# A change to a kernel

A Trainium2 kernel in raw Bass. Each change is traced through the code before it is run; then its result is given, and at the end why.

## The inputs

From the reference program:

~~~python
kernel_name = 'mk_adj_resnorm_d4_adj_r2_f2ff0d'
~~~

The reference program's inputs, by name, type and shape:

~~~text
x: float32 [8, 1024, 128]
adj: float32 [1024, 1024]
L0_gnn_Wg0: float32 [128, 128]
L0_gnn_bg0: float32 [128]
L0_gnn_Wg1: float32 [128, 128]
L0_gnn_bg1: float32 [128]
L0_gnn_Wih: float32 [4, 512, 128]
L0_gnn_Whh: float32 [4, 512, 128]
L0_gnn_bih: float32 [4, 512]
L0_gnn_bhh: float32 [4, 512]
L1_gnn_w1_loop: float32 [128, 128]
L1_gnn_w1_neigh: float32 [128, 128]
L1_gnn_b1: float32 [128]
L1_gnn_w2_loop: float32 [128, 128]
L1_gnn_w2_neigh: float32 [128, 128]
L1_gnn_b2: float32 [128]
L2_gnn_W1: float32 [256, 128]
L2_gnn_b1: float32 [256]
L2_gnn_g1: float32 [256]
L2_gnn_be1: float32 [256]
L2_gnn_W2: float32 [128, 256]
L2_gnn_b2: float32 [128]
L2_gnn_g2: float32 [128]
L2_gnn_be2: float32 [128]
L3_gnn_W: float32 [128, 128]
L3_gnn_a: float32 [256, 1]
~~~

## The kernel

This version passes the check below. Parts that the changes do not touch are left out, as marked.

~~~python
from contextlib import ExitStack
import concourse.bass as bass
from concourse import mybir
P = 128
B, T, D = 8, 1024, 128
NT = T // P
HALF = 512
SKIPS = 4
GATE_I, GATE_F, GATE_G, GATE_O = range(4)
HID = 256
NHC = HID // P
LN_EPS = 1e-5
# ... lines 13 to 21 left out
AX_X = mybir.AxisListType.X
def program(nc, x, adj, Wg0, bg0, Wg1, bg1, Wih, Whh, bih, bhh,
            w1_loop, w1_neigh, b1, w2_loop, w2_neigh, b2,
            W1, c1, g1, be1, W2, c2, g2, be2, W3, a3, out, upto=99):
    root = ExitStack()
    def sb(ctx, name, shape, dt=F32):
        return ctx.enter_context(nc.sbuf_tensor(name, shape, dt))
    def sbr(ctx, name, shape, dt=F32):
        return ctx.enter_context(nc.sbuf_tensor(name, shape, dt, side="right"))
    def sem(name):
        return root.enter_context(nc.semaphore(name))
    with root:
        PS = root.enter_context(nc.psum_tensor("PS", [P, 8, HALF], F32))
        ident = sb(root, "ident", [P, P])
# ... lines 36 to 48 left out
        cols = sb(root, "cols", [P, 32])
        dinv = sb(root, "dinv", [P, NT])
# ... lines 51 to 60 left out
        C_LSTM = 11
        NROWS = 11
        def col(n):
            return cols[:, n:n + 1]
        def bank2(n):
            return PS[:, n:n + 2, :].rearrange("p a b -> p (a b)")
        passed = sem("passed")
        def settle(eng):
            eng.sem_inc(passed, 1)
# ... lines 70 to 73 left out
        def adj_half(bank, lh, ll, h, stop=True, sources=range(NT)):
            cs = slice(h * HALF, (h + 1) * HALF)
            for st in sources:
                mm = passes(PS[:, bank + h, :], lh[:, st, :], ll[:, st, :], ATh[:, st, cs], ATl[:, st, cs],
                            st == 0, stop and st == NT - 1)
            return mm
        def times_adj(bank, lh, ll, last_terms=None):
            for h in range(2):
                cs = slice(h * HALF, (h + 1) * HALF)
                for st in range(NT):
                    mm = passes(PS[:, bank + h, :], lh[:, st, :], ll[:, st, :], ATh[:, st, cs], ATl[:, st, cs],
                                st == 0, st == NT - 1 and last_terms is None)
                if last_terms is not None:
                    mm = last_terms(bank, h, cs)
            return mm
        def node_major(bank, lh, ll, wh, wl, first=True):
            for st in range(NT):
                o = PS[:, bank + st // 4, (st % 4) * P:(st % 4 + 1) * P]
                mm = passes(o, lh[:, st * P:(st + 1) * P], ll[:, st * P:(st + 1) * P], wh, wl, first, True)
            return mm
        def transposes(bank, blocks):
            for n, block_ap in enumerate(blocks):
                mm = nc.tensor.transpose(PS[:, bank + n // 4, (n % 4) * P:(n % 4 + 1) * P], block_ap, ident[:, :])
            return mm
        dinv_row = sb(root, "dinv_row", [P, T])
        graph = ExitStack()
        ATh = sb(graph, "ATh", [P, NT, T], F32R)
        ATl = sb(graph, "ATl", [P, NT, T], F32R)
        lstm = ExitStack()
        WIh = sb(lstm, "WIh", [P, SKIPS, 4, P], F32R)
        WIl = sb(lstm, "WIl", [P, SKIPS, 4, P], F32R)
        WHh = sb(lstm, "WHh", [P, SKIPS - 1, 4, P], F32R)
        WHl = sb(lstm, "WHl", [P, SKIPS - 1, 4, P], F32R)
        s0 = ExitStack()
        B0 = sb(s0, "B0", [P, T])
        bg1r = sb(s0, "bg1r", [P, HALF], F32R)
        onesr = sb(s0, "onesr", [P, P], F32R)
        s1 = ExitStack()
        NAT = sb(s1, "NAT", [P, NT, T])
        ones = sb(s1, "ones", [P, P])
        STG = sb(s1, "STG", [P, 7, D])
        W1s = sb(s1, "W1s", [P, NHC, P])
        W2s = sb(s1, "W2s", [P, HID])
        a_rows = sb(s1, "a_rows", [P, 2, P])
        wa = sb(s1, "wa", [P, 2])
        bg0_rows = sb(s1, "bg0_rows", [P, D])
        bg0h = sb(s1, "bg0h", [P, D], F32R)
        bg0l = sb(s1, "bg0l", [P, D], F32R)
# ... lines 122 to 132 stand in the diff
        deg = sb(s1, "deg", [P, NT])
        diag = sb(s1, "diag", [P, NT, P])
        WIs = sb(s1, "WIs", [P, SKIPS * 4, P])
        WHs = sb(s1, "WHs", [P, (SKIPS - 1) * 4, P])
# ... lines 137 to 167 stand in the diff
                    act.dma_start(vecs[n:n + k, :], v.rearrange("(k p) -> k p", p=P)).then_inc(vec_in, 16)
# ... lines 169 to 182 stand in the diff
                nc.gpsimd.memset(ones[:, :], 1.0).then_inc(konst, 1)
                nc.gpsimd.memset(neg_half[:, :], -0.5).then_inc(konst, 1)
                nc.gpsimd.memset(bg1r[:, :].bitcast(F32), 0.0).then_inc(konst, 1)
                pool.wait_ge(konst, 4)
                nc.gpsimd.affine_select(out=ident[:, :], in_=ident[:, :], compare_op=ALU.not_equal, fill=1.0,
                                        base=0, pattern=[[-1, P]], channel_multiplier=1).then_inc(konst, 1)
                pool.wait_ge(konst, 5)
                nc.gpsimd.tensor_copy(identr[:, :], ident[:, :]).then_inc(konst, 1)
                nc.gpsimd.tensor_copy(onesr[:, :], ones[:, :]).then_inc(konst, 1)
                pool.wait_ge(pool0, 1)
                nc.gpsimd.tensor_tensor(dinv[:, :], deg[:, :], neg_half[:, :], ALU.pow).then_inc(pool0, 1)
            @block.vector
            def _(dve):
                count = [0]
                def done(ins):
# ... lines 198 to 206 stand in the diff
                done(nc.vector.tensor_copy(V4, bg1w))
# ... lines 208 to 217 stand in the diff
                done(nc.vector.tensor_copy(W3h[:, 0:D], STG[:, 6, :]))
                done(nc.vector.tensor_copy(W3h[:, D:D + 2], wa[:, :]))
                done(nc.vector.tensor_tensor(W3l[:, 0:D], STG[:, 6, :], W3h[:, 0:D].bitcast(F32), ALU.subtract))
                done(nc.vector.tensor_tensor(W3l[:, D:D + 2], wa[:, :], W3h[:, D:D + 2].bitcast(F32), ALU.subtract))
# ... lines 222 to 302 stand in the diff
                self.sem, self.n, self.unit, self.credit = sem(name), n, unit, credit
            def reach(self, eng, b, k):
                i, plus, mul = b if len(b) == 3 else (*b, 1)
                eng.wait_ge(self.sem, i * (mul * self.n * self.unit) + ((plus * self.n + k) * self.unit + self.credit))
        class Norm:
            def __init__(self, name, n, slot):
# ... lines 309 to 312 left out
            def done(self, eng, b, k):
                self.finished[k - 1].reach(eng, b, 1)
            def dve_stats(self, dve, b, k, rows):
                s = self.slot + k - 1
                settle(dve)
# ... lines 318 to 321 left out
                settle(dve)
# ... lines 323 to 325 left out
            def scale(self, eng, engine, b, k, rows, to):
                s = self.slot + k - 1
                self.rstd.reach(eng, b, k)
                if engine is nc.gpsimd:
                    settle(eng)
                for t in range(NT):
                    ins = engine.tensor_scalar(to[:, t, :], rows[:, t, :], MV[:, s, t, 0:1], RSTD[:, s, t:t + 1],
                                               ALU.subtract, ALU.mult)
                ins.then_inc(self.finished[k - 1].sem, 1)
            def act_scale(self, act, b, k, rows, to, signal, half):
# ... lines 336 to 338 left out
                for t in range(half * NT // 2, (half + 1) * NT // 2):
                    ins = nc.scalar.activation(to[:, t, :], rows[:, t, :], ACT.Identity,
                                               bias=SHIFT[:, s, t:t + 1], scale=RSTD[:, s, t:t + 1])
                ins.then_inc(signal, 1)
            def pool(self, pool, b, k, shifts=False):
                s = self.slot + k - 1
                self.var.reach(pool, b, k)
                settle(pool)
                if shifts:
                    nc.gpsimd.tensor_scalar(NM[:, s, :], MV[:, s, :, 0], -1.0, None, ALU.mult)
                nc.gpsimd.tensor_scalar(VE[:, s, :], MV[:, s, :, 1], LN_EPS, None, ALU.add).then_inc(self.eps.sem, 1)
                self.eps.reach(pool, b, k)
                nc.gpsimd.tensor_tensor(RSTD[:, s, :], VE[:, s, :], neg_half[:, :], ALU.pow).then_inc(self.rstd.sem, 1)
                if shifts:
                    self.rstd.reach(pool, b, k)
                    nc.gpsimd.tensor_tensor(SHIFT[:, s, :], NM[:, s, :], RSTD[:, s, :], ALU.mult).then_inc(self.shift.sem, 1)
        def flat(t):
            return t.rearrange("p a b -> p (a b)")
        def tiles(t):
            return t[:, :].rearrange("p (t d) -> p t d", t=NT)
        x1_dram = nc.dram_tensor("x1_dram", (B, P, NT * D), F32, kind="Internal").ap()
        fused = ExitStack()
        XL = sb(fused, "XL", [P, NT, D])
        N0h, N0l = (sb(fused, n, [P, NT, D], F32R) for n in ("N0h", "N0l"))
        F0h, F0l = (sb(fused, n, [P, T], F32R) for n in ("F0h", "F0l"))
        Z0 = sb(fused, "Z0", [P, T])
        HN = sb(fused, "HN", [P, TPAD])
# ... lines 366 to 368 left out
        Z1 = sb(fused, "Z1", [P, T])
        HT = sb(fused, "HT", [P, TPAD])
# ... lines 371 to 373 left out
        C, IG, TC, HS = (sb(fused, n, [P, HALF]) for n in ("C", "IG", "TC", "HS"))
        PT, PL = 4, 6
# ... lines 376 to 386 left out
        xl_in = Signal("xl_in", 1, 16)
# ... lines 388 to 392 left out
        px = Signal("lead_x", 1)
        pxh = Signal("lead_xh", 1)
# ... lines 395 to 410 left out
        def pe_lead_adj_x(pe, g, h):
# ... lines 412 to 415 left out
            mm = adj_half(PL, N0h, N0l, h)
            if h == 1:
                mm.then_inc(pl.sem, 1)
        def pe_lead_wg0(pe, g):
            dl.reach(pe, g, 1)
            for h in range(2):
                hs = slice(h * HALF, (h + 1) * HALF)
                mm = passes(PS[:, PL + h, :], Mh[:, 0, :], Ml[:, 0, :], F0h[:, hs], F0l[:, hs], True, True)
# ... lines 424 to 429 left out
        def pe_lead_adj(pe, g, h):
            if h == 0:
                dl.reach(pe, g, 4)
            mm = adj_half(PL, N0h, N0l, h)
# ... lines 434 to 445 left out
        def pe_trail_conv(pe, l, layer, first, last):
            for h in range(2):
# ... lines 448 to 452 left out
                if NT - 1 in sources:
                    hs = slice(h * HALF, (h + 1) * HALF)
                    mm = passes(PS[:, PT + h, :], Mh[:, 2 + 2 * layer, :], Ml[:, 2 + 2 * layer, :], F1h[:, hs], F1l[:, hs], False, True)
# ... lines 456 to 460 left out
        def pe_unit(pe, b, u):
# ... lines 462 to 467 left out
            for g in gates_of(k):
                mm = passes(PS[:, g, 0:n], WIh[:, p - 1, g], WIl[:, p - 1, g], XSh[:, c0:c0 + n], XSl[:, c0:c0 + n], True, k == 0)
# ... lines 470 to 550 left out
        def dve_inputs(dve, b, p, n):
            src = (HN if p == 1 else HT)[:, 0:p * n].rearrange("q (w k) -> q k w", k=p)
            hi, lo = (t[:, 0:p * n].rearrange("q (k w) -> q k w", k=p) for t in (XSh, XSl))
# ... lines 554 to 556 left out
        def dve_unit(dve, b, u, l):
            p, k, w0, n = UNITS[u]
            gi, gf, gg, go = (gates[g][:, 0:n] for g in (GATE_I, GATE_F, GATE_G, GATE_O))
            c, ig, tc, hs = (t[:, 0:n] for t in (C, IG, TC, HS))
# ... lines 561 to 572 left out
            if k == p - 1:
                m = min(n, T // p)
                dst = HT[:, w0:w0 + n] if p == 1 else HT[:, 0:m * p].rearrange("q (w k) -> q w k", k=p)[:, :, k]
                nc.vector.tensor_tensor(dst, go[:, 0:m], tc[:, 0:m], ALU.mult).then_inc(h_ok.sem, 1)
            else:
                nc.vector.tensor_tensor(hs, go, tc, ALU.mult).then_inc(h_ok.sem, 1)
                h_ok.reach(dve, b, u + 1)
                nc.vector.tensor_copy(HRh[:, 0:n], hs).then_inc(hr_h.sem, 1)
                hr_h.reach(dve, b, STATES_BEFORE[u] + 1)
                nc.vector.tensor_tensor(HRl[:, 0:n], hs, HRh[:, 0:n].bitcast(F32), ALU.subtract).then_inc(state_ok.sem, 1)
# ... lines 583 to 587 left out
        def dve_low(lo, full, hi):
            return nc.vector.tensor_tensor(lo, full, hi.bitcast(F32), ALU.subtract)
        def dve_fill(dve, u, g, l):
            if l and u == 0:
                xn_in.reach(dve, l, 1)
                pt.reach(dve, l, 1)
                nc.vector.tensor_tensor(flat(XN[:, :, :]), flat(XN[:, :, :]), bank2(PT), ALU.add).then_inc(dt_.sem, 1)
            if u == 1:
                if l:
                    dt_.reach(dve, l, 1)
                    norm.dve_stats(dve, l, 1, XN)
                if g:
                    al.reach(dve, g, 1)
                    dve_low(F0l[:, :], bank2(PL), F0h[:, :]).then_inc(dl.sem, 1)
                if l:
                    norm.scale(dve, nc.vector, l, 1, XN, XN)
            if u == 2:
                if g:
                    pl.reach(dve, g, 2)
                    nc.vector.tensor_tensor(Z0[:, :], bank2(PL), B0[:, :], ALU.add).then_inc(dl.sem, 1)
                if l:
                    at.reach(dve, l, 1)
                    dve_low(F1l[:, :], bank2(PT), F1h[:, :]).then_inc(dt_.sem, 1)
                if g:
                    al.reach(dve, g, 2)
                    nc.vector.scalar_tensor_tensor(out=F0l[:, :], in0=Z0[:, :], scalar=0.0, in1=F0h[:, :].bitcast(F32),
                                                   op0=ALU.max, op1=ALU.subtract).then_inc(dl.sem, 1)
            if u == 3:
                if l:
                    at.reach(dve, l, 2)
                    dve_low(flat(N1l[:, :, :]), bank2(PT), flat(N1h[:, :, :])).then_inc(dt_.sem, 1)
                if g:
                    al.reach(dve, g, 3)
                    dve_low(flat(N0l[:, :, :]), bank2(PL), flat(N0h[:, :, :])).then_inc(dl.sem, 1)
            if l and u == 4:
                at.reach(dve, l, 4)
                dve_low(F1l[:, :], Z1[:, :], F1h[:, :]).then_inc(dt_.sem, 1)
            if l and u == 6:
                at.reach(dve, l, 5)
                dve_low(flat(N1l[:, :, :]), bank2(PT), flat(N1h[:, :, :])).then_inc(dt_.sem, 1)
            if l and u == 10:
                pt.reach(dve, l, 7)
                nc.vector.scalar_tensor_tensor(out=Z1[:, :], in0=flat(XN[:, :, :]), scalar=1.5, in1=bank2(PT),
                                               op0=ALU.mult, op1=ALU.add).then_inc(y2.sem, 1)
                y2.reach(dve, l, 2)
                norm.dve_stats(dve, l, 2, tiles(Z1))
        norm = Norm("norm", 2, 0)
        with nc.Block() as block:
# ... lines 636 to 644 left out
                with pe.Fori(1, B - 1) as i:
                    batch((i, 0), (i, 1), (i, -1))
                batch((B - 1, 0), None, (B - 1, -1))
                for u in range(NU):
                    pe_fill(pe, u, None, (B - 1, 0))
            @block.scalar
# ... lines 651 to 656 stand in the diff
                        act_fill(act, u, g, l)
                for u in range(NU):
                    act_fill(act, u, (0, 0), None)
                batch((0, 0), (0, 1), None)
                with act.Fori(1, B - 1) as i:
                    batch((i, 0), (i, 1), (i, -1))
# ... lines 663 to 666 left out
            def _(dve):
                def next_inputs(b, g):
# ... lines 669 to 671 left out
                    dve_inputs(dve, g, 1, T)
                def batch(b, g, l):
                    for u in range(NU):
                        if g and u == NU - 1:
                            next_inputs(b, g)
                        dve_unit(dve, b, u, l)
                        if u in (1, 6):
                            dve_next_inputs(dve, b, u)
                        dve_fill(dve, u, g, l)
                        if u not in (1, 6):
# ... lines 682 to 687 stand in the diff
                batch((0, 0), (0, 1), None)
                with dve.Fori(1, B - 1) as i:
                    batch((i, 0), (i, 1), (i, -1))
# ... lines 691 to 696 stand in the diff
                    xl_in.reach(pool, g, 1)
                    if later(g, 0):
                        pl.reach(pool, (g[0], g[1] - 1), 4)
                    settle(pool)
                    nc.gpsimd.tensor_copy(flat(N0h[:, :, :]), flat(XL[:, :, :])).then_inc(pxh.sem, 1)
                    pxh.reach(pool, g, 1)
                    nc.gpsimd.tensor_tensor(flat(N0l[:, :, :]), flat(XL[:, :, :]), flat(N0h[:, :, :]).bitcast(F32),
# ... lines 704 to 710 stand in the diff
                norm.pool(pool, (0, 0), 2)
                with pool.Fori(2, B - 2) as i:
                    norm.pool(pool, (i, -1), 1)
                    second_scale((i, -2))
                    split_x((i, 2))
                    norm.pool(pool, (i, -1), 2)
                for l in range(B - 3, B):
# ... lines 718 to 724 stand in the diff
                    sp.dma_start(XL[:, :, :], x[g].rearrange("(t p) d -> p t d", p=P)).then_inc(xl_in.sem, 16)
                def load_trail(l):
                    sp.dma_start(XN[:, :, :], x[l].rearrange("(t p) d -> p t d", p=P)).then_inc(xn_in.sem, 16)
                def store(l, at_):
                    norm.done(sp, l, 2)
                    sp.dma_start(x1_dram[at_], Z1[:, :]).then_inc(x1_out.sem, 16)
                load_lead(0)
                load_trail(0)
                for g in range(2):
                    px.reach(sp, (g, 0), 1)
                    load_lead(g + 1)
                with sp.Fori(0, B - 3) as l:
                    px.reach(sp, (l, 2), 1)
# ... lines 738 to 763 left out
        PENT = sbr(late, "PENT", [P, NT, T], BF16)
        l2 = ExitStack()
        HP1 = sb(l2, "HP1", [P, B, T])
# ... lines 767 to 769 left out
        Ah, Al = (sb(l2a, n, [P, T], F32R) for n in ("Ah", "Al"))
        ZZ = sb(l2a, "ZZ", [P, T])
# ... lines 772 to 777 left out
        w1_ok = Signal("w1_ok", NHC)
# ... lines 779 to 795 left out
        with nc.Block() as block:
            @block.sync
            def _(sp):
                def load(b, s):
                    sp.dma_start(flat(X2[s][:, :, :]), x1_dram[index(b)]).then_inc(x2_in[s], 16)
# ... lines 801 to 826 left out
            def _(dve):
# ... lines 828 to 845 left out
                def y_low(b, s):
                    y_hi.reach(dve, b, 1)
                    for t in range(NT):
                        ins = nc.vector.scalar_tensor_tensor(out=Yl[s][:, t, :], in0=X2[s][:, t, :], scalar=dinv[:, t:t + 1],
# ... lines 850 to 868 left out
            def _(pe):
                def agg(b, s, h):
                    if h == 0:
                        y_lo.reach(pe, b, 1)
                    mm = adj_half(2 * s, Yh[s], Yl[s], h)
                    if h == 1:
                        mm.then_inc(agg_ok.sem, 1)
                def body(b, s, more):
# ... lines 877 to 880 left out
                    for c in range(NHC):
                        for h in range(2):
                            hs = slice(h * HALF, (h + 1) * HALF)
                            mm = passes(PS[:, 4 + 2 * c + h, :], W1Th[:, c, :], W1Tl[:, c, :], Ah[:, hs], Al[:, hs], True, True)
# ... lines 885 to 899 left out
        def batch_norm_params(block, groups, base_dve, base_pool):
            @block.vector
            def _(dve):
                n = [base_dve]
                def done(ins):
                    n[0] += 1
                    ins.then_inc(bn_dve, 1)
                    dve.wait_ge(bn_dve, n[0])
# ... lines 908 to 934 left out
        with nc.Block() as block:
# ... lines 936 to 995 left out
            def _(pe):
                def products(b):
                    for s in range(2):
                        if later(b[:2], 0):
                            y3_ok.reach(pe, ahead(b, -1), s + 1)
                        for c in range(NHC):
                            rl.reach(pe, b, NHC * s + c + 1)
                            mm = passes(PS[:, s, :], W2Th[:, c, :], W2Tl[:, c, :], Rh[s][:, c, :], Rl[s][:, c, :], c == 0, c == NHC - 1)
# ... lines 1004 to 1023 left out
        RRT = sb(l3, "RRT", [2 * NT, P])
        NTT, NV = 2, 4
        TT = [sb(l3, f"tt{k}", [P, T]) for k in range(NTT)]
        V = [sb(l3, f"v{k}", [P, T]) for k in range(NV)]
# ... lines 1028 to 1042 left out
        rr_pe, rrt_ok = Signal("rr_pe", 1), Signal("rrt_ok", 1)
# ... lines 1044 to 1052 left out
        front_norm, back_norm = Norm("front", 1, 0), Norm("back", 1, 1)
        ones2 = sb(l3, "ones2", [P, NT, 1])
        PARTS = ((0, 2, 3), (2, 3, 2))
        def att(t):
            return PS[:, t // 3, (t % 3) * (D + 1):(t % 3 + 1) * (D + 1)]
# ... lines 1058 to 1074 left out
        with nc.Block() as block:
            @block.sync
            def _(sp):
                def step(q, c, m, f, k, o):
                    if o:
# ... lines 1080 to 1082 left out
                        settle(sp)
                    if k:
                        sp.dma_start(flat(XR[:, :, :]), x3_dram[index(k)]).then_inc(xr_in.sem, 16)
                    if f:
                        x3_ok.reach(sp, f, 2)
                        sp.dma_start(x3_dram[index(f)], flat(X3[:, :, :])).then_inc(x3_out.sem, 16)
                    if m:
                        rrt_ok.reach(sp, m, 1)
                        sp.dma_start(rows_dram[index(m)], RRT[:, :]).then_inc(rows_out.sem, 16)
                        rows_out.reach(sp, m, 1)
                        settle(sp)
# ... lines 1094 to 1101 stand in the diff
            @block.scalar
            def _(act):
                nc.scalar.preload_act_table(ACT.Exp)
                def exps(b, j):
                    m_ok.reach(act, b, j + 1)
                    nc.scalar.activation(V[j % NV][:, :], V[j % NV][:, :], ACT.Exp).then_inc(e_ok.sem, 1)
                def step(q, c, m, f, k, o):
                    if f and q == 0:
                        settle(act)
                        nc.scalar.activation(Z3[:, :], HW[:, index(f), 0:T], ACT.Identity, bias=bnp[:, 2, 4:5], scale=bnp[:, 2, 3:4]).then_inc(z_ok.sem, 1)
                    if k and q == 3:
                        att_pe.reach(act, k, NT)
                        for b0, b1, n in PARTS:
                            t0, t1 = 3 * b0, 3 * b0 + n * (b1 - b0)
                            nc.scalar.activation(flat(ATT[:, t0:t1, :]).rearrange("p (b n) -> p b n", b=b1 - b0),
                                                 PS[:, b0:b1, 0:n * (D + 1)], ACT.Copy).then_inc(att_ok.sem, 1)
                    if c:
                        if q == 0:
                            rb_in.reach(act, c, 1)
                        v_ok.reach(act, c, q - NTT + 1)
# ... lines 1122 to 1130 stand in the diff
                        exps(c, q - 2)
                    if o and q in (1, 2):
# ... lines 1133 to 1138 stand in the diff
                    if f and q == 7:
                        wh_pe.reach(act, f, 1)
                        settle(act)
                        for b0, b1, n in PARTS:
                            t0, t1 = 3 * b0, 3 * b0 + n * (b1 - b0)
                            nc.scalar.activation(HW[:, index(f), t0 * (D + 2):t1 * (D + 2)].rearrange("p (b n) -> p b n", b=b1 - b0),
                                                 PS[:, 5 + b0:5 + b1, 0:n * (D + 2)], ACT.Copy).then_inc(wh_ok.sem, 1)
                act.sem_inc(att_ok.sem, att_ok.credit)
                turns(act, step)
# ... lines 1148 to 1158 stand in the diff
                        nc.gpsimd.tensor_copy(tiles_of(m)[:, :, D:D + 1], ones2[:, :, :]).then_inc(ones_ok.sem, 1)
                    if k and q == 7:
                        back_norm.pool(pool, k, 1, shifts=True)
                nc.gpsimd.memset(ones2[:, :, :], 1.0).then_inc(ones2_ok, 1)
                pool.wait_ge(ones2_ok, 1)
                turns(pool, step)
            @block.vector
            def _(dve):
                MAXIMA = (0, 1, 1, 3, 5, 7, 8, 8, 8)
                def step(q, c, m, f, k, o):
                    if c:
                        att_pe.reach(dve, c, q - NV + 1)
                        tt_ok.reach(dve, c, q + 1)
                        nc.vector.scalar_tensor_tensor(out=V[q % NV][:, :], in0=RB[:, index(c), 0:T], scalar=S2C[:, index(c), 0, q:q + 1],
                                                       in1=TT[q % NTT][:, :], op0=ALU.add, op1=ALU.max).then_inc(v_ok.sem, 1)
                    if f and q == 5:
                        f_hi.reach(dve, f, 1)
                        nc.vector.tensor_tensor(F3l[:, :], bank2(5), F3h[:, :].bitcast(F32), ALU.subtract).then_inc(f_lo.sem, 1)
                    if m:
                        if q == 0:
                            s2_pe.reach(dve, m, 1)
                        for t in range(MAXIMA[q], MAXIMA[q + 1]):
                            settle(dve)
                            nc.vector.tensor_tensor_reduce(junk3[:, :], PENN[:, t, :], bank2(3), 1.0, 2 * BLOCKED,
                                                           ALU.add, ALU.max, MX[:, t:t + 1]).then_inc(mx.sem, 1)
                            mx.reach(dve, m, t + 1)
                        if q == 5:
                            wh_ok.reach(dve, m, 2)
                            settle(dve)
                            s1, s2 = tiles_of(m)[:, :, D], tiles_of(m)[:, :, D + 1]
                            nc.vector.tensor_tensor(MX[:, :], MX[:, :], s1, ALU.add).then_inc(small.sem, 1)
                            nc.vector.tensor_copy(S2C[:, index(m), 0, :], s2).then_inc(small.sem, 1)
                            small.reach(dve, m, 2)
                            nc.vector.scalar_tensor_tensor(out=MX[:, :], in0=MX[:, :], scalar=ALPHA, in1=MX[:, :],
                                                           op0=ALU.mult, op1=ALU.max).then_inc(small.sem, 1)
                            nc.vector.tensor_scalar(S2C[:, index(m), 1, :], s2, ALPHA, None, ALU.mult).then_inc(small.sem, 1)
                            small.reach(dve, m, 4)
                            nc.vector.tensor_tensor(RR[:, 0:NT], s1, MX[:, :], ALU.subtract).then_inc(small.sem, 1)
                            nc.vector.scalar_tensor_tensor(out=RR[:, NT:2 * NT], in0=s1, scalar=ALPHA, in1=MX[:, :],
                                                           op0=ALU.mult, op1=ALU.subtract).then_inc(small.sem, 1)
                            small.reach(dve, m, 6)
                    if f and q == 0:
                        x3_in.reach(dve, f, 1)
                        zt_ok.reach(dve, f, 1)
                        nc.vector.tensor_tensor(flat(X3[:, :, :]), flat(X3[:, :, :]), bank2(5), ALU.add).then_inc(y_ok.sem, 1)
                    if f and q == 1:
                        y_ok.reach(dve, f, 1)
                        front_norm.dve_stats(dve, f, 1, X3)
                    if k and q == 6:
                        att_ok.reach(dve, k, 2)
                        settle(dve)
# ... lines 1210 to 1212 left out
                        for t in range(NT):
                            ins = nc.vector.scalar_tensor_tensor(out=XR[:, t, :], in0=ATT[:, t, 0:D], scalar=REC[:, t:t + 1], in1=XR[:, t, :],
# ... lines 1215 to 1222 left out
            def _(pe):
                def sums(b, j):
# ... lines 1225 to 1228 left out
                    for t in range(NT):
                        mm = nc.tensor.matmul(att(t), V[j % NV][:, t * P:(t + 1) * P], wh(b, j),
                                              start=(j == 0 and t % 3 == 0), stop=(j == NT - 1), skip_group_check=True)
                    mm.then_inc(att_pe.sem, 1)
                def step(q, c, m, f, k, o):
# ... lines 1234 to 1248 left out
                    if f and q == 6:
                        f_lo.reach(pe, f, 1)
                        for h in range(2):
                            hs = slice(h * HALF, (h + 1) * HALF)
                            mm = passes(PS[:, 3 + h, :], A2h[:, 1, :], A2l[:, 1, :], F3h[:, hs], F3l[:, hs], True, True)
# ... lines 1254 to 1256 left out
                        for t in range(NT):
                            ts = slice(t * P, (t + 1) * P)
                            mm = passes(PS[:, 5 + t // 3, (t % 3) * (D + 2):(t % 3 + 1) * (D + 2)], F3h[:, ts], F3l[:, ts], W3h[:, :], W3l[:, :], True, True)
# ... lines 1260 to 1283 left out
~~~

## The check

Each version is built for the chip and then run in the instruction-level simulator with its race detector on. The run must end, and the outputs must be finite and agree with the reference within bounds. A version can fail by a data race, a semaphore race, a deadlock, NaN or inf, wrong values, a read of memory that it has not written, or a refusal by the build. The simulator fills memory that was never written with NaN and refuses most reads of bytes that still belong to an earlier tile.

## Change 1, to the kernel above

~~~diff
--- before.py
+++ after.py
@@ -122,11 +122,11 @@
         bg1s = sb(s1, "bg1s", [1, D])
         bg1hs = sb(s1, "bg1hs", [1, D], F32R)
         bg1lo = sb(s1, "bg1lo", [1, HALF], F32R)
-        bg1t = sb(s1, "bg1t", [1, D])
         vecs = sb(s1, "vecs", [16, P])
         lb = sb(s1, "lb", [16, P])
         lb2 = sb(s1, "lb2", [16, P])
         junk = sb(s1, "junk", [P, P])
+        ajunk = sb(s1, "ajunk", [P, T])
         rsum = sb(s1, "rsum", [P, NT])
         csum = sb(s1, "csum", [P, NT, 2])
         dsum = sb(s1, "dsum", [P, NT])
@@ -137,31 +137,37 @@
         NI, NH = SKIPS, SKIPS - 1
         lw_t, lw_hi, lw_lo = (sem(n) for n in ("lw_t", "lw_hi", "lw_lo"))
         adj_in = [sem(f"adj_in{n}") for n in range(NT)]
-        mats_in, vec_in, lw_in, konst, dve0, act0, pe0, pool0, moved, diagonals = (
-            sem(n) for n in ("mats_in", "vec_in", "lw_in", "konst", "dve0", "act0", "pe0", "pool0", "moved", "diagonals"))
+        mats_in, bg0_in, vec_in, lw_in, konst, dve0, pool0, moved, diagonals = (
+            sem(n) for n in ("mats_in", "bg0_in", "vec_in", "lw_in", "konst", "dve0", "pool0", "moved", "diagonals"))
+        adj_t, adj_hi, adj_lo, col_sum, row_sum = (sem(n) for n in ("adj_t", "adj_hi", "adj_lo", "col_sum", "row_sum"))
+        bg0_ok, squares_t, b0_t, row_t = (sem(n) for n in ("bg0_ok", "squares_t", "b0_t", "row_t"))
+        LW_BANKS = (0, 1, 4, 5, 6, 7, 0)
         def row(v):
             return v.rearrange("(a n) -> a n", a=1)
+        def adj_block(n):
+            return n % NT, n // NT
         with nc.Block() as block:
             @block.sync
             def _(sp):
                 for n in range(NT):
                     sp.dma_start(NAT[:, n, :], adj[n * P:(n + 1) * P, :]).then_inc(adj_in[n], 16)
+                    if n == 3:
+                        sp.dma_start(bg0_rows[:, :], row(bg0).broadcast_to([P, D])).then_inc(bg0_in, 16)
                 sp.dma_start(WIs[:, :, :], Wih.rearrange("s (g p) d -> p (s g) d", p=P)).then_inc(lw_in, 16)
                 sp.dma_start(WHs[:, :, :], Whh[1:SKIPS].rearrange("s (g p) d -> p (s g) d", p=P)).then_inc(lw_in, 16)
+                for n, w in enumerate((Wg0, Wg1, w1_loop, w1_neigh, w2_loop, w2_neigh, W3)):
+                    sp.dma_start(STG[:, n, :], w).then_inc(mats_in, 16)
+                sp.dma_start(W1s[:, :, :], W1.rearrange("(c p) d -> p c d", p=P)).then_inc(mats_in, 16)
+                sp.dma_start(W2s[:, :], W2).then_inc(mats_in, 16)
+                for n in range(2):
+                    sp.dma_start(a_rows[:, n, :], a3[n * P:(n + 1) * P, :].rearrange("o u -> u o").broadcast_to([P, P])).then_inc(mats_in, 16)
+                sp.dma_start(bg1s[:, :], row(bg1)).then_inc(mats_in, 16)
                 sp.wait_ge(dve0, 3)
                 sp.wait_ge(konst, 7)
                 sp.dma_start(bg1r[1:2, :].bitcast(F32), bg1lo[:, :].bitcast(F32)).then_inc(moved, 16)
                 sp.wait_ge(moved, 16)
             @block.scalar
             def _(act):
-                for n, w in enumerate((Wg0, Wg1, w1_loop, w1_neigh, w2_loop, w2_neigh, W3)):
-                    act.dma_start(STG[:, n, :], w).then_inc(mats_in, 16)
-                act.dma_start(W1s[:, :, :], W1.rearrange("(c p) d -> p c d", p=P)).then_inc(mats_in, 16)
-                act.dma_start(W2s[:, :], W2).then_inc(mats_in, 16)
-                act.dma_start(bg0_rows[:, :], row(bg0).broadcast_to([P, D])).then_inc(mats_in, 16)
-                for n in range(2):
-                    act.dma_start(a_rows[:, n, :], a3[n * P:(n + 1) * P, :].rearrange("o u -> u o").broadcast_to([P, P])).then_inc(mats_in, 16)
-                act.dma_start(bg1s[:, :], row(bg1)).then_inc(mats_in, 16)
                 n = 0
                 for v in (b1, b2, c1, g1, be1, c2, g2, be2):
                     k = v.shape[0] // P
@@ -169,14 +175,26 @@
                     n += k
                 act.dma_start(lb[:, :], bih.rearrange("s (g p) -> (s g) p", p=P)).then_inc(vec_in, 16)
                 act.dma_start(lb2[:, :], bhh.rearrange("s (g p) -> (s g) p", p=P)).then_inc(vec_in, 16)
+                sums = 0
+                for h in range(2):
+                    for n in range(4 * h, 4 * h + 4):
+                        act.wait_ge(adj_in[n], 16)
+                        if n:
+                            act.wait_ge(row_sum, n)
+                        nc.scalar.activation(ajunk[:, :], NAT[:, n, :], ACT.Copy, accum_out=rsum[:, n:n + 1]).then_inc(row_sum, 1)
+                    act.wait_ge(row_sum, 4 * h + 4)
+                    for n in range(NT * h, NT * h + NT):
+                        act.wait_ge(adj_t, n + 1)
+                        st, _ = adj_block(n)
+                        nc.scalar.activation(ATh[:, st, h * HALF:(h + 1) * HALF], PS[:, n % 8, :], ACT.Copy).then_inc(adj_hi, 1)
+                        if n:
+                            act.wait_ge(col_sum, n)
+                        nc.scalar.activation(ajunk[:, 0:HALF], PS[:, n % 8, :], ACT.Copy, accum_out=csum[:, st, h:h + 1]).then_inc(col_sum, 1)
+                act.wait_ge(col_sum, 2 * NT)
                 for n in range(NI + NH):
                     act.wait_ge(lw_t, n + 1)
                     hi = WIh[:, n] if n < NI else WHh[:, n - NI]
-                    nc.scalar.activation(hi.rearrange("p g o -> p (g o)"), PS[:, n, :], ACT.Copy).then_inc(lw_hi, 1)
-                for n in range(2 * NT):
-                    act.wait_ge(pe0, n + 1)
-                    st, h = n // 2, n % 2
-                    nc.scalar.activation(ATh[:, st, h * HALF:(h + 1) * HALF], PS[:, n % 8, :], ACT.Copy).then_inc(act0, 1)
+                    nc.scalar.activation(hi.rearrange("p g o -> p (g o)"), PS[:, LW_BANKS[n], :], ACT.Copy).then_inc(lw_hi, 1)
             @block.gpsimd
             def _(pool):
                 nc.gpsimd.memset(ident[:, :], 0.0).then_inc(konst, 1)
@@ -198,9 +216,21 @@
                     count[0] += 1
                     ins.then_inc(dve0, 1)
                     dve.wait_ge(dve0, count[0])
-                dve.wait_ge(mats_in, 16 * 13)
+                def adj_low(n):
+                    dve.wait_ge(adj_hi, n + 1)
+                    st, h = adj_block(n)
+                    hs = slice(h * HALF, (h + 1) * HALF)
+                    nc.vector.tensor_tensor(ATl[:, st, hs], PS[:, n % 8, :], ATh[:, st, hs].bitcast(F32), ALU.subtract).then_inc(adj_lo, 1)
+                dve.wait_ge(konst, 7)
+                dve.wait_ge(bg0_in, 16)
+                nc.vector.tensor_copy(bg0h[:, :], bg0_rows[:, :]).then_inc(bg0_ok, 1)
+                dve.wait_ge(bg0_ok, 1)
+                nc.vector.tensor_tensor(bg0l[:, :], bg0_rows[:, :], bg0h[:, :].bitcast(F32), ALU.subtract).then_inc(bg0_ok, 1)
+                for n in range(2 * NT):
+                    adj_low(n)
+                dve.wait_ge(adj_lo, 2 * NT)
+                dve.wait_ge(mats_in, 16 * 12)
                 dve.wait_ge(vec_in, 16 * 10)
-                dve.wait_ge(konst, 7)
                 V4 = bg1r[0:1, :].rearrange("p (r d) -> p r d", r=4)
                 bg1w = bg1s[:, :].rearrange("p (r d) -> p r d", r=1).broadcast_to([1, 4, D])
                 done(nc.vector.tensor_copy(bg1hs[:, :], bg1s[:, :]))
@@ -208,10 +238,26 @@
                 done(nc.vector.tensor_tensor(bg1lo[:, :].rearrange("p (r d) -> p r d", r=4), bg1w,
                                              V4.bitcast(F32), ALU.subtract))
                 done(nc.vector.tensor_tensor(lb[:, :], lb[:, :], lb2[:, :], ALU.add))
+                for n in range(NI + NH):
+                    dve.wait_ge(lw_hi, n + 1)
+                    hi, lo = (WIh[:, n], WIl[:, n]) if n < NI else (WHh[:, n - NI], WHl[:, n - NI])
+                    nc.vector.tensor_tensor(lo.rearrange("p g o -> p (g o)"), PS[:, LW_BANKS[n], :],
+                                            hi.rearrange("p g o -> p (g o)").bitcast(F32), ALU.subtract).then_inc(lw_lo, 1)
+                for n in range(NT):
+                    done(nc.vector.tensor_tensor_reduce(junk[:, :], NAT[:, n, n * P:(n + 1) * P], ident[:, :], 1.0, 0.0,
+                                                        ALU.mult, ALU.add, dsum[:, n:n + 1]))
+                dve.wait_ge(row_sum, NT)
+                dve.wait_ge(col_sum, 2 * NT)
+                done(nc.vector.tensor_tensor(deg[:, :], rsum[:, :], csum[:, :, 0], ALU.add))
+                done(nc.vector.tensor_tensor(deg[:, :], deg[:, :], csum[:, :, 1], ALU.add))
+                done(nc.vector.scalar_tensor_tensor(out=deg[:, :], in0=deg[:, :], scalar=1.0, in1=dsum[:, :],
+                                                    op0=ALU.add, op1=ALU.subtract))
+                nc.vector.tensor_copy(junk[:, 0:NT], deg[:, :]).then_inc(pool0, 1)
                 done(nc.vector.tensor_copy(Mh[:, :, :], STG[:, 0:MATS, :]))
                 done(nc.vector.tensor_tensor(Ml[:, :, :], STG[:, 0:MATS, :], Mh[:, :, :].bitcast(F32), ALU.subtract))
-                done(nc.vector.tensor_copy(bg0h[:, :], bg0_rows[:, :]))
-                done(nc.vector.tensor_tensor(bg0l[:, :], bg0_rows[:, :], bg0h[:, :].bitcast(F32), ALU.subtract))
+                dve.wait_ge(pool0, 2)
+                for n in range(NT):
+                    nc.vector.tensor_scalar(diag[:, n, :], ident[:, :], dinv[:, n:n + 1], None, ALU.mult).then_inc(diagonals, 1)
                 for n in range(2):
                     done(nc.vector.tensor_tensor_reduce(junk[:, :], STG[:, 6, :], a_rows[:, n, :], 1.0, 0.0,
                                                         ALU.mult, ALU.add, wa[:, n:n + 1]))
@@ -222,81 +268,65 @@
                 for n in range(2):
                     done(nc.vector.tensor_scalar(A2h[:, n, :], ones[:, :], W3h[:, D + n:D + n + 1].bitcast(F32), None, ALU.mult))
                     done(nc.vector.tensor_scalar(A2l[:, n, :], ones[:, :], W3l[:, D + n:D + n + 1].bitcast(F32), None, ALU.mult))
-                for n in range(NI + NH):
-                    dve.wait_ge(lw_hi, n + 1)
-                    hi, lo = (WIh[:, n], WIl[:, n]) if n < NI else (WHh[:, n - NI], WHl[:, n - NI])
-                    nc.vector.tensor_tensor(lo.rearrange("p g o -> p (g o)"), PS[:, n, :],
-                                            hi.rearrange("p g o -> p (g o)").bitcast(F32), ALU.subtract).then_inc(lw_lo, 1)
-                for n in range(2 * NT):
-                    dve.wait_ge(act0, n + 1)
-                    st, h = n // 2, n % 2
-                    hs = slice(h * HALF, (h + 1) * HALF)
-                    nc.vector.tensor_tensor(ATl[:, st, hs], PS[:, n % 8, :], ATh[:, st, hs].bitcast(F32), ALU.subtract).then_inc(dve0, 1)
-                    nc.vector.tensor_reduce(csum[:, st, h:h + 1], PS[:, n % 8, :], AX_X, ALU.add).then_inc(dve0, 1)
-                count[0] += 4 * NT
-                for n in range(NT):
-                    nc.vector.tensor_reduce(rsum[:, n:n + 1], NAT[:, n, :], AX_X, ALU.add).then_inc(dve0, 1)
-                    count[0] += 1
-                    done(nc.vector.tensor_tensor_reduce(junk[:, :], NAT[:, n, n * P:(n + 1) * P], ident[:, :], 1.0, 0.0,
-                                                        ALU.mult, ALU.add, dsum[:, n:n + 1]))
-                dve.wait_ge(dve0, count[0])
-                done(nc.vector.tensor_tensor(deg[:, :], rsum[:, :], csum[:, :, 0], ALU.add))
-                done(nc.vector.tensor_tensor(deg[:, :], deg[:, :], csum[:, :, 1], ALU.add))
-                done(nc.vector.scalar_tensor_tensor(out=deg[:, :], in0=deg[:, :], scalar=1.0, in1=dsum[:, :],
-                                                    op0=ALU.add, op1=ALU.subtract))
-                nc.vector.tensor_copy(junk[:, 0:NT], deg[:, :]).then_inc(pool0, 1)
-                dve.wait_ge(pe0, 2 * NT + 1)
-                sq = PS[:, 0, :].rearrange("p (c d) -> p c d", c=4)
+                dve.wait_ge(squares_t, 1)
+                sq = PS[:, 1, :].rearrange("p (c d) -> p c d", c=4)
                 done(nc.vector.tensor_copy(W1Th[:, :, :], sq[:, 0:2, :]))
                 done(nc.vector.tensor_tensor(W1Tl[:, :, :], sq[:, 0:2, :], W1Th[:, :, :].bitcast(F32), ALU.subtract))
                 done(nc.vector.tensor_copy(W2Th[:, :, :], sq[:, 2:4, :]))
                 done(nc.vector.tensor_tensor(W2Tl[:, :, :], sq[:, 2:4, :], W2Th[:, :, :].bitcast(F32), ALU.subtract))
-                done(nc.vector.tensor_copy(cols[:, 0:NROWS], PS[:, 1, 0:NROWS]))
-                done(nc.vector.tensor_copy(cols[:, C_LSTM:C_LSTM + 16], PS[:, 1, 16:32]))
+                done(nc.vector.tensor_copy(cols[:, 0:NROWS], PS[:, 4, 0:NROWS]))
+                done(nc.vector.tensor_copy(cols[:, C_LSTM:C_LSTM + 16], PS[:, 4, 16:32]))
                 done(nc.vector.tensor_scalar(col(C_B2), col(C_B2), 0.5, None, ALU.mult))
-                dve.wait_ge(pe0, 2 * NT + 2)
-                done(nc.vector.tensor_copy(B0[:, :], bank2(2)))
-                dve.wait_ge(pool0, 2)
-                for n in range(NT):
-                    nc.vector.tensor_scalar(diag[:, n, :], ident[:, :], dinv[:, n:n + 1], None, ALU.mult).then_inc(diagonals, 1)
-                dve.wait_ge(pe0, 2 * NT + 3)
-                nc.vector.tensor_copy(dinv_row[:, :], bank2(4)).then_inc(dve0, 1)
+                dve.wait_ge(b0_t, 1)
+                nc.vector.tensor_copy(B0[:, :], bank2(2)).then_inc(dve0, 1)
+                dve.wait_ge(row_t, 1)
+                nc.vector.tensor_copy(dinv_row[:, :], bank2(5)).then_inc(dve0, 1)
+                dve.wait_ge(dve0, count[0] + 2)
             @block.tensor
             def _(pe):
-                pe.wait_ge(konst, 7)
-                pe.wait_ge(lw_in, 32)
-                for n in range(NI + NH):
+                def weights(n):
                     for k in range(4):
                         src = WIs[:, 4 * n + k, :] if n < NI else WHs[:, 4 * (n - NI) + k, :]
-                        mm = nc.tensor.transpose(PS[:, n, k * P:(k + 1) * P], src, ident[:, :])
+                        mm = nc.tensor.transpose(PS[:, LW_BANKS[n], k * P:(k + 1) * P], src, ident[:, :])
                     mm.then_inc(lw_t, 1)
-                for n in range(NT):
-                    pe.wait_ge(adj_in[n], 16)
+                pe.wait_ge(konst, 7)
                 for n in range(2 * NT):
-                    st, h = n // 2, n % 2
-                    if n < NI + NH:
-                        pe.wait_ge(lw_lo, n + 1)
+                    st, h = adj_block(n)
+                    if st == 0:
+                        for k in range(4):
+                            pe.wait_ge(adj_in[4 * h + k], 16)
                     if n >= 8:
-                        pe.wait_ge(dve0, 18 + 2 * (n - 8) + 2)
+                        pe.wait_ge(col_sum, n - 8 + 1)
+                        pe.wait_ge(adj_lo, n - 8 + 1)
                     for k in range(4):
                         mm = nc.tensor.transpose(PS[:, n % 8, k * P:(k + 1) * P],
                                                  NAT[:, 4 * h + k, st * P:(st + 1) * P], ident[:, :])
-                    mm.then_inc(pe0, 1)
-                pe.wait_ge(dve0, 18 + 4 * NT)
-                for c in range(NHC):
-                    nc.tensor.transpose(PS[:, 0, c * P:(c + 1) * P], W1s[:, c, :], ident[:, :])
-                    nc.tensor.transpose(PS[:, 0, (2 + c) * P:(3 + c) * P], W2s[:, c * P:(c + 1) * P], ident[:, :])
-                nc.tensor.transpose(PS[:, 1, 0:NROWS], vecs[0:NROWS, :], ident[0:NROWS, 0:NROWS])
-                nc.tensor.transpose(PS[:, 1, 16:32], lb[:, :], ident[0:16, 0:16]).then_inc(pe0, 1)
+                    mm.then_inc(adj_t, 1)
+                pe.wait_ge(lw_in, 32)
+                pe.wait_ge(adj_lo, 2 * NT)
+                pe.wait_ge(col_sum, 2 * NT)
+                for n in range(NI + NH - 1):
+                    weights(n)
+                pe.wait_ge(bg0_ok, 2)
                 for h in range(2):
                     hs = slice(h * HALF, (h + 1) * HALF)
                     for st in range(NT):
                         mm = passes(PS[:, 2 + h, :], bg0h[:, :], bg0l[:, :], ATh[:, st, hs], ATl[:, st, hs], st == 0, st == NT - 1)
-                mm.then_inc(pe0, 1)
+                mm.then_inc(b0_t, 1)
+                pe.wait_ge(lw_lo, 1)
+                weights(NI + NH - 1)
+                pe.wait_ge(lw_lo, NI + NH - 1)
+                pe.wait_ge(mats_in, 16 * 12)
+                pe.wait_ge(dve0, 4)
+                for c in range(NHC):
+                    nc.tensor.transpose(PS[:, 1, c * P:(c + 1) * P], W1s[:, c, :], ident[:, :])
+                    nc.tensor.transpose(PS[:, 1, (2 + c) * P:(3 + c) * P], W2s[:, c * P:(c + 1) * P], ident[:, :])
+                nc.tensor.transpose(PS[:, 4, 0:NROWS], vecs[0:NROWS, :], ident[0:NROWS, 0:NROWS])
+                nc.tensor.transpose(PS[:, 4, 16:32], lb[:, :], ident[0:16, 0:16]).then_inc(squares_t, 1)
                 pe.wait_ge(diagonals, NT)
                 for h in range(2):
-                    mm = nc.tensor.matmul(PS[:, 4 + h, :], ones[:, :], diag[:, 4 * h:4 * h + 4, :], start=True, stop=True)
-                mm.then_inc(pe0, 1)
+                    mm = nc.tensor.matmul(PS[:, 5 + h, :], ones[:, :], diag[:, 4 * h:4 * h + 4, :], start=True, stop=True)
+                mm.then_inc(row_t, 1)
         s1.close()
         class Signal:
             def __init__(self, name, n, unit=1, credit=0):
@@ -651,6 +681,8 @@
             def _(act):
                 nc.scalar.preload_act_table(ACT.Sigmoid)
                 act.sem_inc(x1_out.sem, 16)
+                xl_in.reach(act, (0, 0), 1)
+                nc.scalar.activation(flat(N0h[:, :, :]), flat(XL[:, :, :]), ACT.Copy).then_inc(pxh.sem, 1)
                 def batch(b, g, l):
                     for u in range(NU):
                         act_unit(act, b, u)
@@ -682,6 +714,8 @@
                             dve_next_inputs(dve, b, u)
                 nc.vector.memset(HT[:, T:TPAD], 0.0)
                 dve.sem_inc(y2.sem, 1)
+                pxh.reach(dve, (0, 0), 1)
+                dve_low(flat(N0l[:, :, :]), flat(XL[:, :, :]), flat(N0h[:, :, :])).then_inc(px.sem, 1)
                 for u in range(NU):
                     dve_fill(dve, u, (0, 0), None)
                 next_inputs(None, (0, 0))
@@ -691,6 +725,7 @@
                 batch((B - 1, 0), None, (B - 1, -1))
                 for u in range(NU):
                     dve_fill(dve, u, None, (B - 1, 0))
+                norm.scale(dve, nc.vector, (B - 1, 0), 2, tiles(Z1), tiles(Z1))
             @block.gpsimd
             def _(pool):
                 def split_x(g):
@@ -704,7 +739,7 @@
                                             ALU.subtract).then_inc(px.sem, 1)
                 def second_scale(l):
                     norm.scale(pool, nc.gpsimd, l, 2, tiles(Z1), tiles(Z1))
-                for g in range(3):
+                for g in range(1, 3):
                     split_x((g, 0))
                 norm.pool(pool, (0, 0), 1)
                 split_x((3, 0))
@@ -718,7 +753,6 @@
                     norm.pool(pool, (l, 0), 1)
                     second_scale((l - 1, 0))
                     norm.pool(pool, (l, 0), 2)
-                second_scale((B - 1, 0))
             @block.sync
             def _(sp):
                 def load_lead(g):
@@ -1094,8 +1128,8 @@
                         sp.dma_start(RB[:, index(m), :], rows_dram[index(m)].rearrange("(o t) p -> o (t p)", o=1).broadcast_to([P, 2 * T])).then_inc(rb_in.sem, 16)
                     if f and not (isinstance(f[0], int) and f[0] + f[1] == B - 1):
                         x3_out.reach(sp, f, 1)
+                        settle(sp)
                         x3t_ok.reach(sp, f, 1)
-                        settle(sp)
                         sp.dma_start(flat(X3[:, :, :]), x1_dram[index(ahead(f, 1))]).then_inc(x3_in.sem, 16)
                 sp.dma_start(flat(X3[:, :, :]), x1_dram[0]).then_inc(x3_in.sem, 16)
                 turns(sp, step, n=1, last=B - 3)
@@ -1122,9 +1156,6 @@
                         settle(act)
                         nc.scalar.activation(TT[q % NTT][:, :], RB[:, index(c), T:2 * T], ACT.Identity,
                                              bias=S2C[:, index(c), 1, q:q + 1]).then_inc(tt_ok.sem, 1)
-                    if m and q == 6:
-                        rr_pe.reach(act, m, 1)
-                        nc.scalar.activation(RRT[:, :], PS[0:2 * NT, 7, 0:P], ACT.Copy).then_inc(rrt_ok.sem, 1)
                     if q < 2 and k:
                         exps(k, NT - 2 + q)
                     if q >= 2 and c:
@@ -1133,6 +1164,9 @@
                         back_norm.act_scale(act, o, 1, XR, XR, res_ok.sem, q - 1)
                     if f and q in (3, 4):
                         front_norm.act_scale(act, f, 1, X3, X3, x3_ok.sem, q - 3)
+                    if m and q == 6:
+                        rr_pe.reach(act, m, 1)
+                        nc.scalar.activation(RRT[:, :], PS[0:2 * NT, 7, 0:P], ACT.Copy).then_inc(rrt_ok.sem, 1)
                     if f and q == 5:
                         x3t_ok.reach(act, f, 1)
                         nc.scalar.activation(F3h[:, :], bank2(5), ACT.Copy).then_inc(f_hi.sem, 1)
@@ -1148,11 +1182,11 @@
             @block.gpsimd
             def _(pool):
                 def step(q, c, m, f, k, o):
-                    if f and q == 2:
-                        front_norm.pool(pool, f, 1, shifts=True)
                     if c:
                         v_ok.reach(pool, c, q + 1)
                         nc.gpsimd.tensor_tensor(V[q % NV][:, :], V[q % NV][:, :], PENT[:, q, :], ALU.add).then_inc(m_ok.sem, 1)
+                    if f and q == 2:
+                        front_norm.pool(pool, f, 1, shifts=True)
                     if m and q == 6:
                         small.reach(pool, m, 6)
                         settle(pool)
~~~

### Trace

1. The diff in order.
- s1 buffers: `bg1t` goes, `ajunk` [P, T] comes.
- Semaphores: `act0` and `pe0` go. `bg0_in`, `adj_t`, `adj_hi`, `adj_lo`, `col_sum`, `row_sum`, `bg0_ok`, `squares_t`, `b0_t`, `row_t` come. `LW_BANKS` and `adj_block` are new.
- SP: takes the weight loads from ACT; `bg0_rows` goes on its own semaphore.
- ACT: row and column sums with `accum_out`, `ATh` in h-major order, then the LSTM highs.
- DVE: `bg0` split and `adj_low` first, then LSTM lows, `deg`, `diag`, the squares from banks 1 and 4, and `dinv_row` from 5 and 6.
- PE: adjacency first, then six weights, B0, the seventh weight, squares, row.
- Fused phase: batch 0 of `N0h`/`N0l` on ACT and DVE; the last scale of `Z1` on DVE.
- Attention phase: `settle(sp)` moves before the `x3t_ok` wait, the `RRT` copy moves later, and `front_norm.pool` moves after the add.

2. Loads. `mats_in` gets 7 + 1 + 1 + 2 + 1 = 12 increments, and both waits ask for 16 * 12, the total. `bg0_in` has one DMA and a wait for 16. `lw_in` is awaited at 32, both DMAs. No partial count is trusted.

3. `dve0`. The first `done` calls are `bg1hs` = 1, `V4` = 2, `bg1lo` = 3, `lb` = 4. SP waits for 3, PE for 4. `V4` lies in `bg1r`, whose memset is covered by the earlier `dve.wait_ge(konst, 7)`. `vecs` reaches PE through DVE's `vec_in` wait followed by `dve0` 4. At the end `count[0] + 2` covers the two plain increments. The counts agree.

4. PSUM reuse on PE. Adjacency blocks n = 0..7 use banks 0..7. Block 8 waits `col_sum` 1 and `adj_lo` 1, block 15 waits 8 and 8. The weights wait both at 16. Weights 0..5 use banks 0, 1, 4, 5, 6, 7, B0 uses 2 and 3, and weight 6 takes bank 0 after `lw_lo` 1. Squares in 1 and 4 and the row in 5 and 6 come after `lw_lo` 6. PE never overwrites a bank that still has a reader.

5. Could the new order deadlock? DVE at lw_lo n needs ACT's `lw_hi`, which needs `lw_t`. PE gives the first six before it waits for `bg0_ok`, which DVE gave at the start. The seventh needs only `lw_lo` 1. `diag` needs `pool0` 2; Pool gets `pool0` 1 from the `junk` copy. `junk` is rewritten only after `pool0` 2. The chain has no cycle.

6. Who reads each adjacency bank, and when? ACT runs, for n = 0:
`nc.scalar.activation(ATh[...], PS[:, n % 8, :], ACT.Copy).then_inc(adj_hi, 1)` and then `nc.scalar.activation(ajunk[:, 0:HALF], PS[:, n % 8, :], ACT.Copy, accum_out=csum[...]).then_inc(col_sum, 1)`.
DVE runs `dve.wait_ge(adj_hi, n + 1)` and then reads `PS[:, n % 8, :]` in `adj_low`.
After `adj_hi` becomes 1, ACT's second read of bank 0 and DVE's read of bank 0 are both free to start. For n = 0 ACT has no wait between them. For n = 7 it has `col_sum` 7, an ACT count; DVE waits only for `adj_hi` 8. For n = 15, `col_sum` 15 and `adj_hi` 16 likewise say nothing about each other.
Does anything else order the pair? `adj_lo` is awaited by PE and by DVE, never by ACT here, and `col_sum` is awaited by DVE only after the loop. Nothing does. Both reads cover all 128 partitions of one bank. The Trainium skill's PSUM page states that two different engines on one bank and quadrant at once collide, reads against reads included, with wrong data. In the replaced code both later reads stood on DVE, after ACT's copy. Here they overlap in every one of 16 blocks whenever DVE keeps pace.

7. `ajunk` on ACT. Row sums n = 1..3 wait `row_sum` n, and column sums wait `row_sum` 4 and then `col_sum` n. At h = 1, n = 4 the waits are `adj_in[4]` and `row_sum` 4, the latter already met. The last writer of `ajunk[:, 0:HALF]` is column sum n = 7, which raises `col_sum` to 8; the new activation writes all of `ajunk` with no wait for that 8. This is an unordered write after write on one engine. The Trainium skill calls the ACT queue strict FIFO, which does not say that the first write has landed. Both results are discarded, so values are safe, but the access order is not closed by any wait.

8. Values in setup. `csum[:, st, h]` and `rsum[:, n]` are each written once by accumulation, and `deg` waits for `row_sum` 8 and `col_sum` 16. `adj_block(n)` gives st = n % 8, h = n // 8, the same on all three engines. The sum is still row plus column plus one minus the diagonal.

9. Fused phase, batch 0. ACT writes `N0h` after `xl_in`, DVE waits `pxh` 1, writes `N0l` and raises `px`. SP reloads `XL` only after `px` 1, so both readers are done. Pool starts at g = 1 and waits `pl` of batch 0, which lies behind this `px`. The order holds. The last `norm.scale` on DVE waits `rstd` for batch B-1, which Pool raises after its scale of B-2 and a `settle`. The increments of the finished count stay ordered. `norm.done` needs that last increment and gets it.

10. Attention phase. `x3_out` is awaited before the moved `settle(sp)`, and `x3t_ok` still precedes the reload of `X3`. At q = 2 Pool's norm follows `v_ok` 3, which DVE raises without needing that norm; its user on ACT is at q = 3. The `RRT` copy at q = 6 follows exps(c, 4), whose `m_ok` 5 is due earlier. No cycle appears.

11. Space. `ajunk` adds 4 KiB and `bg1t` gives back 0.5 KiB; the printed tensors stay clear of the limit, and the complete total cannot be formed.

12. Weighing. Counts, deadlock and values close. Two places stay open: the ACT and DVE reads of one PSUM bank in step 6, present from the first block on, and the write after write on `ajunk` in step 7, at n = 4. Both are of the data race kind. The forecast is a race report in the setup block, with the remaining chance that the check accepts read against read and same-engine writes.

Verdict before the run: it fails with a data race (chance of passing: 27 in 100).

### Result

The version failed with a data race.

~~~text
PsumBankConflict: PSUM bank conflict (core 0): DVE READ(PS) and the earlier Activation READ(PS) both use PSUM bank 0, partitions 0-31, and nothing orders them: the earlier instruction is Activation instruction #16 and engine DVE is only synchronized with Activation instructions through #15.
Prior Instruction I-105 : ACT Activation out=[dt.float32@ajunk_set:[[1024, 128], [1, 512]], dt.float32@csum_set:[[16, 128], [1, 1]]] in=[dt.float32@PS_set:[[4096, 128], [1, 512]], 0, 1, 0] func=ActivationFunctionType.Copy  update:S[col_sum]++1
Current Instruction I-217 : DVE TensorTensor wait:S[adj_hi]>=1 out=[dt.float32r@ATl_set:[[8192, 128], [1, 512]]] in=[dt.float32@PS_set:[[4096, 128], [1, 512]], dt.float32@ATh_set:[[8192, 128], [1, 512]]] op=AluOpType.subtract  update:S[adj_lo]++1
~~~

## Trying a fix

Step 6 found this. I-105 is ACT's `col_sum` read of bank 0, Activation #16; I-217 is `adj_low(0)`, whose `adj_hi` wait synchronizes DVE only through #15. DVE must wait for `col_sum` too. Step 7's unawaited eighth `col_sum`, before ACT rewrites `ajunk`, is closed too.

~~~diff
--- before.py
+++ after.py
@@ -178,4 +178,6 @@
                 sums = 0
                 for h in range(2):
+                    if h:
+                        act.wait_ge(col_sum, NT * h)
                     for n in range(4 * h, 4 * h + 4):
                         act.wait_ge(adj_in[n], 16)
@@ -219,4 +221,5 @@
                 def adj_low(n):
                     dve.wait_ge(adj_hi, n + 1)
+                    dve.wait_ge(col_sum, n + 1)
                     st, h = adj_block(n)
                     hs = slice(h * HALF, (h + 1) * HALF)
~~~

Each `adj_low(n)` now follows both ACT reads of its bank, and PE still refills a bank only after `adj_lo`. ACT never waits for DVE directly; `col_sum` n + 1 needs only block n from PE, which needs at most `adj_lo` n - 7, so no cycle arises. The wait for 8 follows the eighth increment on ACT. No count or space changes. A fault in the fused or attention phase, hidden until now, is the remaining risk. Chance of passing: 83 in 100.

The patched version passed the check.

The run confirms that, with both waits in place, the setup block and all later phases pass the check; the patched version was not run on a chip. The `col_sum` wait in `adj_low` cures the bank conflict and keeps the change, giving up only the overlap of DVE's read with ACT's second read of the same bank. The wait ahead of the `ajunk` write was not tested alone, so the run does not prove that it was needed.

## Why change 1 failed

The Trainium skill's PSUM page gives the rule: two engines on one bank and quadrant at once collide, reads against reads included, mostly with wrong data and with status 1004. On trn2 the two reads would be exposed to this whenever they overlap. Before the change the `csum` reduction ran on DVE behind its own subtract, so ACT had one read per adjacency block, covered by `act0`.

The trace in hindsight. The forecast of a data race in the setup block was right, and step 6 decided it. Step 7's second doubt, the unordered writes of `ajunk` at n = 4, was not reported in this run; the patched version closes it with `act.wait_ge(col_sum, NT * h)`. Steps 9 and 10 rested partly on left-out lines (the rest of `dve_stats`, the body of `turns`); the patched version keeps those edits, so the simulator has no objection to them. Step 11 left its total unformed, and the build of the patched version settles that it fits.

To carry over. When a change adds a PSUM access on one engine after the increment that releases another engine onto the same bank and quadrant, check that a wait orders the added access and the other engine's access, in either direction, even where both only read.
